# A change to a kernel

A Trainium2 kernel in raw Bass for eight cores. Each change is traced through the code before it is run; then its result is given, and at the end why.

## The inputs

From the reference program:

~~~python
kernel_name = 'mk_macaron_d1_jaxref_1024_869aa3'
def setup_inputs(seed: int = 0):
    np.random.seed(seed)
    _w = jnp.asarray
    def _L0_attn_setup():
        import jax, jax.numpy as jnp
        import numpy as np
        N_HEADS = 16
        HEAD_DIM = 64
        ROPE_BASE = 10000.0
        EPS = 1e-06
        def _rope_tables(T, hd, dtype):
            inv_freq = 1.0 / ROPE_BASE ** (jnp.arange(0, hd, 2, dtype=jnp.float32) / hd)
            freqs = jnp.arange(T, dtype=jnp.float32)[:, None] * inv_freq[None, :]
            cos = jnp.cos(freqs)[None, :, None, :].astype(dtype)
            sin = jnp.sin(freqs)[None, :, None, :].astype(dtype)
            return (cos, sin)
        def _apply_rope(x, cos, sin):
            d = x.shape[-1] // 2
            x1, x2 = (x[..., :d], x[..., d:])
            return jnp.concatenate([x1 * cos + x2 * sin, -x1 * sin + x2 * cos], axis=-1)
        key = jax.random.key(seed)
        k1, k2, k3, k4 = jax.random.split(key, 4)
        B, T, C = (4, 1024, 1024)
        x = jax.random.normal(k1, (B, T, C), dtype=jnp.float32)
        W_qkv = jax.random.normal(k2, (3 * C, C), dtype=jnp.float32) * (1.0 / np.sqrt(C))
        W_out = jax.random.normal(k3, (C, C), dtype=jnp.float32) * (1.0 / np.sqrt(C))
        hyp_k = jnp.exp(jax.random.normal(k4, (1, N_HEADS, 1, 1), dtype=jnp.float32))
        return {'x': x, 'W_qkv': W_qkv, 'W_out': W_out, 'hyp_k': hyp_k}
    _L0_attn_in = _L0_attn_setup()
    def _L0_ffn_setup():
        import jax, jax.numpy as jnp
        import numpy as np
        B, S, H, E, K, I = (4, 2048, 1024, 8, 2, 4096)
        GATE_EPS = 1e-06
        LN_EPS = 1e-05
        key = jax.random.key(seed)
        k0, k1, k2, k3 = jax.random.split(key, 4)
        x = jax.random.normal(k0, (B, S, H), jnp.float32)
        gate_w = jax.random.normal(k1, (E, H), jnp.float32) * np.float32(np.sqrt(2.0 / (H + E)))
        expert_bias = jnp.zeros((E,), jnp.float32)
        w_up = jax.random.normal(k2, (E, I, H), jnp.float32) * np.float32(np.sqrt(2.0 / (H + I)))
        w_down = jax.random.normal(k3, (E, H, I), jnp.float32) * np.float32(np.sqrt(2.0 / (H + I)))
        return {'x': x, 'gate_w': gate_w, 'expert_bias': expert_bias, 'w_up': w_up, 'w_down': w_down}
    _L0_ffn_in = _L0_ffn_setup()
    _d = {
        "L0_attn_x": _L0_attn_in["x"],
        "L0_attn_W_qkv": _L0_attn_in["W_qkv"],
        "L0_attn_W_out": _L0_attn_in["W_out"],
        "L0_attn_hyp_k": _L0_attn_in["hyp_k"],
        "L0_ffn_gate_w": _L0_ffn_in["gate_w"],
        "L0_ffn_expert_bias": _L0_ffn_in["expert_bias"],
        "L0_ffn_w_up": _L0_ffn_in["w_up"],
        "L0_ffn_w_down": _L0_ffn_in["w_down"],
    }
    _x0 = _d["L0_attn_x"]
    _d["L0_attn_x"] = jax.random.normal(jax.random.fold_in(jax.random.key(seed), 1), (8, 2048, 1024), dtype=_x0.dtype)
    del _x0
    return _d
~~~

## The kernel

This version passes the check below. Parts that the changes do not touch are left out, as marked.

~~~python
import numpy as np
from contextlib import ExitStack
import ml_dtypes
import concourse.bass as bass
import concourse.mybir as mybir
from concourse.bass_utils import run_bass_kernel_spmd
F32 = mybir.dt.float32
BF16 = mybir.dt.bfloat16
I32 = mybir.dt.int32
U32 = mybir.dt.uint32
AF = mybir.ActivationFunctionType
ALU = mybir.AluOpType
AX = mybir.AxisListType.X
T, C, II, E, NH, HD = 2048, 1024, 4096, 8, 16, 64
NJ, NM, NJB = 16, 8, 4
NT = 39
NSL = NT * 128
NG = 10
NP = 20
NU = 16
LN_EPS = 1e-5
# ... lines 22 to 27 stand in the diff
    "cst", "cst_t", "cst_n", "cst_mm", "cst_v",
    "xl0", "xl1", "xl2", "ln_mv", "ln_nb", "ln_out", "tr_pe", "tr_ev", "ln_ab",
    "gate_mm", "gate_sh", "gate_ex", "gate_A", "rt_mm", "rt_slot", "rt_tab",
    "zero", "xs_zero", "scat", "xsl0", "xsl1", "xsl2", "xsl3", "xt_mm", "xt_ev", "xt_ea",
    "wl0", "wl1", "wl2", "w_cv", "w_ca",
    "up_mm", "gelu", "th_mm", "h_ev", "hst0", "hst1",
    "hl0", "hl1", "hl2", "dn_mm", "dn_ev", "yst0", "yst1", "yst2", "yst3",
    "cg0", "cg1", "cg2", "o_mv", "o_rs", "cb_t", "cb_xa", "cb_st0", "cb_st1", "cb_st2",
# ... lines 36 to 42 stand in the diff
    "opst0", "opst1", "opst2",
)
class Own:
    def __init__(self, eng, sem):
        self.eng, self.sem, self.n = eng, sem, 0
    def done(self, inst):
        self.n += 1
        inst.then_inc(self.sem, 1)
    def wait(self):
        if self.n:
            self.eng.wait_ge(self.sem, self.n)
def build_nc():
    nc = bass.Bass("TRN2", target_bir_lowering=False,
                   detect_race_conditions=False)
    def ext(name, shape, dtype=F32):
        return nc.dram_tensor(name, shape, dtype, kind="ExternalInput").ap()
    x_d = ext("x", [T, C])
# ... lines 60 to 64 left out
    eb_d = ext("eb", [1, E])
    hyp_d = ext("hyp", [1, NH])
    kcmap_d = ext("kcmap", [128, 4])
    crep_d = ext("crep", [128, T], BF16)
    srep_d = ext("srep", [128, T], BF16)
# ... lines 70 to 75 left out
    y_d = nc.dram_tensor("y", [T, C], F32, kind="ExternalOutput").ap()
    xA_d = nc.dram_tensor("xA", [T, C], F32, kind="Internal").ap()
    xB_d = nc.dram_tensor("xB", [T, C], F32, kind="Internal").ap()
    xs_d = nc.dram_tensor("xs", [NSL, C], BF16, kind="Internal").ap()
    ys_d = nc.dram_tensor("ys", [NSL, C], BF16, kind="Internal").ap()
    qk_d = nc.dram_tensor("qk", [NH, 2, HD + 1, T], BF16, kind="Internal").ap()
    rd_d = nc.dram_tensor("rd", [NH * NJB, 512], F32, kind="Internal").ap()
    h_d = nc.dram_tensor("h", [NU, 128, 40 * 256], BF16, kind="Internal").ap()
    wqkvT_r = wqkvT_d.rearrange("(m p) f -> p m f", p=128)
    wqkvT_r4 = wqkvT_d.rearrange("(m p) (h d) -> p m h d", p=128, d=HD)
    woutT_r = woutT_d.rearrange("(m p) c -> p m c", p=128)
    gwT_r = gwT_d.rearrange("(m p) e -> p m e", p=128)
    SB_BASE = 16896
    def SBA(name, shape, dtype, offset):
        return nc.alloc_sbuf_tensor_at(name, shape, dtype, offset=offset + SB_BASE)
    lnxT = SBA("lnxT", [128, NM * T], BF16, offset=0)
# ... lines 92 to 117 stand in the diff
    XT = SBA("xT", [128, NT * 1024], BF16, offset=0)
    YAC = SBA("yac", [128, NT * 512], F32, offset=0)
    WU = [[SBA(f"wu{i}_{m}", [128, 2048], BF16, offset=81920 + 32768 * i + 4096 * m)
           for m in range(8)] for i in range(2)]
    WQ = [[SBA(f"wq{i}_{q}", [128, 4096], BF16, offset=81920 + 32768 * i + 8192 * q)
           for q in range(4)] for i in range(2)]
    W_ADDR = SB_BASE + 81920
    def weight_piece(u, k):
        if u < NU:
            return WU[u % 2][k][:, :]
        return WQ[u % 2][k // 2][:, (k % 2) * 2048:(k % 2 + 1) * 2048]
# ... lines 129 to 136 left out
    CG = [[SBA(f"cg{i}_{k}", [128, 1024], BF16, offset=155648 + 4096 * i + 2048 * k)
# ... lines 138 to 148 left out
    CREPS = SBA("creps", [128, T], BF16, offset=F0)
    SREPS = SBA("sreps", [128, T], BF16, offset=F0 + 4096)
    IDEN = SBA("iden_s", [128, 128], BF16, offset=F0 + 8192)
    BLKD = SBA("blkd_s", [128, 128], BF16, offset=F0 + 8448)
    ONES = SBA("ones_s", [128, 128], F32, offset=F0 + 8704)
    CONSTS = SBA("consts", [128, 64], F32, offset=F0 + 9216)
    KCMAP = SBA("kcmap_s", [128, 4], F32, offset=F0 + 9472)
# ... lines 156 to 173 left out
    OBB = [SBA(f"obb{i}", [128, 1], F32, offset=F0 + 12096 + 32 * i) for i in range(4)]
# ... lines 175 to 178 left out
    PP = [nc.alloc_psum_tensor(f"pp{i}", [128, 1024], F32) for i in range(4)]
    PB = [PP[i // 2][:, 512 * (i % 2):512 * (i % 2) + 512] for i in range(8)]
    PT = PB[7][:, :].bitcast(BF16)
    PTB = [PT, PB[5][:, :].bitcast(BF16)]
    THB = [PB[4 + i][:, :].bitcast(BF16) for i in range(4)]
    BIAS_LNEPS = CBIAS[:, 0:1]
    BIAS_NEG1 = CBIAS[:, 1:2]
    BIAS_ATTEPS = CBIAS[:, 2:3]
    BIAS_LNHALF = CBIAS[:, 3:4]
    def batch(b):
        h, k = b // 10, b % 10
        Jq = (0, 1, 1, 2, 2, 2, 3, 3, 3, 3)[k]
        sub = k - (0, 1, 3, 6)[Jq]
# ... lines 192 to 197 stand in the diff
        if b < 0 or b >= NBAT or b % 10 not in (0, 2, 5, 9):
            return None
        return 4 * (b // 10) + (0, 2, 5, 9).index(b % 10)
    def ntile(g):
        return min(4, NT - 4 * g)
    def dma_done(n, ring, slot):
        assert n % ring == slot
        return 16 * (n // ring + 1)
    def sync_prog(e, S):
        def load(dst, src, sem):
            e.dma_start(out=dst, in_=src).then_inc(sem, 16)
        def piece(f, u, k):
# ... lines 210 to 213 left out
            load(STG[n % 3][:, :], src[:, k * 2048:(k + 1) * 2048], S[f"wl{n % 3}"])
        def experts(f):
# ... lines 216 to 220 left out
            for t in range(NT):
# ... lines 222 to 224 left out
                load(XROW[x % 4][:, :], xs_d[t * 128:(t + 1) * 128, :], S[f"xsl{x % 4}"])
            for u in range(2 * NU):
# ... lines 227 to 232 left out
                for g in range(NG):
# ... lines 234 to 246 left out
                    e.dma_start(
                        out=bass.AP(HT[r % 3], 0, [[2048, 128], [1024, 2], [1, w]]),
# ... lines 249 to 252 left out
        def combine(c):
            e.wait_ge(S["dn_mm"], (c + 1) * NU * NT)
            for j in range(NJ + 3):
                jj = c * 16 + j
                if j >= 3:
                    e.wait_ge(S["cb_xa"], jj - 2)
                    e.dma_start(out=(xA_d if c == 0 else y_d)[(j - 3) * 128:(j - 2) * 128, :],
                                in_=POOL[(j - 3) % 3][:, :]).then_inc(S[f"cb_st{(j - 3) % 3}"], 16)
                if j < NJ:
# ... lines 262 to 266 left out
                    load(POOL[j % 3][:, :],
                         (x_d if c == 0 else xB_d)[j * 128:(j + 1) * 128, :], S[f"cxl{j % 3}"])
        for dst, src in ((CREPS[:, :], crep_d), (SREPS[:, :], srep_d), (IDEN[:, :], iden_d),
                         (BLKD[:, :], blkd_d), (ONES[:, :], ones_d), (KCMAP[:, :], kcmap_d),
                         (HROW[0:1, 0:NH], hyp_d), (EBR[0:1, :], eb_d),
                         (TRI[:, :], tri_d), (CNT[:, :], cnt_d), (TRM[:, :], trm_d),
                         (POOL[3][:, 0:64], gwT_r[:, :, :])):
            load(dst, src, S["cst"])
        for j in range(NJ):
            if j >= 3:
                e.wait_ge(S["ln_out"], j - 2)
            load(POOL[j % 3][:, :], x_d[j * 128:(j + 1) * 128, :], S[f"xl{j % 3}"])
# ... lines 279 to 285 left out
        for i in range(16):
            m, G = i // 2, i % 2
            if i >= 2:
                e.wait_ge(S["wv_cast"], i - 1)
            load(POOL[i % 2][:, 0:512],
                 wqkvT_r[:, m, 2 * C + G * 512: 2 * C + (G + 1) * 512], S[f"wvld{i % 2}"])
        def qk_weights(b):
            g, side = b // 2, b % 2
            for hf in range(2):
                if b:
                    e.wait_ge(S["qk_cast"], 2 * (b - 1) + hf + 1)
                for hh in range(4):
# ... lines 298 to 330 stand in the diff
            e.wait_ge(S["at_rc"], a + 1)
            load(rd_d[a].rearrange("(p f) -> p f", p=128), RSI[a % 2][:, :], S[f"rd{a % 2}"])
            e.wait_ge(S[f"rd{a % 2}"], dma_done(a, 2, a % 2))
            if a >= 2:
# ... lines 335 to 345 stand in the diff
            if j >= 3:
                e.wait_ge(S["op_xb"], 2 * (j - 2))
                e.dma_start(out=xB_d[(j - 3) * 128:(j - 2) * 128, :],
                            in_=POOL[(j - 3) % 3][:, :]).then_inc(S[f"opst{(j - 3) % 3}"], 16)
            if j < NJ:
                if j >= 3:
                    e.wait_ge(S[f"opst{j % 3}"], 16 * (j // 3))
                    e.wait_ge(S["ln_out"], 32 + j - 2)
                load(POOL[j % 3][:, :], xA_d[j * 128:(j + 1) * 128, :], S[f"opl{j % 3}"])
        experts(1)
# ... lines 356 to 372 left out
    def unit_free_wait(e, S, f, u):
        if u >= 2 + NU:
            e.wait_ge(S["dn_mm"], (f * NU + u - NU - 1) * NT)
        elif u >= 2:
            e.wait_ge(S["up_mm"], (f * NU + u - 1) * NP)
        elif f == 1:
            e.wait_ge(S["dn_mm"], NU * NT)
    def pe_prog(e, S):
        free = {}
        def wait_bank(b):
            if b in free:
                e.wait_ge(S[free[b][0]], free[b][1])
        def transposes(k, src):
# ... lines 386 to 388 left out
            for m in range(NM):
# ... lines 390 to 392 left out
        def gate(f):
            e.wait_ge(S["tr_ev"], 16 if f == 0 else 48)
            e.wait_ge(S["cst_v"], 1)
            for j in range(NJ):
                for m in range(NM):
                    i = e.matmul(PB[6][:, j * 8:(j + 1) * 8],
                                 lnxT[:, m * T + j * 128: m * T + j * 128 + 128],
                                 GWB[:, m * 8:(m + 1) * 8],
                                 start=(m == 0), stop=(m == NM - 1))
            i.then_inc(S["gate_mm"], 1)
            e.wait_ge(S["gate_A"], f + 1)
            e.matmul(PB[0][:, 0:128], TRI[:, 0:128], GAB[:, :], start=True, stop=True)
            e.matmul(PB[0][:, 128:256], TRI[:, 128:256], GAB[:, :], start=True,
                     stop=True).then_inc(S["rt_mm"], 1)
        def experts(f):
            e.wait_ge(S["rt_tab"], f + 1)
            for t in range(NT):
# ... lines 410 to 414 left out
                for m in range(NM):
# ... lines 416 to 419 left out
            regs = [e.alloc_register(f"tile{f}_{t}") for t in range(NT)]
            for t in range(NT):
                e.reg_load(regs[t], ETAB[0:1, t:t + 1])
            def tile_matmuls(t, out, stationary, w_tiles, w_base, w_step):
                col = e.snap(regs[t], min_val=0, max_val=1792)
                n = len(stationary)
                for k in range(n):
                    i = e.matmul(out, stationary[k], w_tiles[k][..., bass.ds(col, 256)],
# ... lines 428 to 446 left out
            for u in range(NU):
                cast_wait(e, S, f * 256 + u * 8 + 7)
                for p in range(NP):
# ... lines 450 to 452 left out
                    for i_t in range(min(2, NT - 2 * p)):
                        t = 2 * p + i_t
                        i = tile_matmuls(
                            t, PB[q % 4][:, i_t * 256:(i_t + 1) * 256],
                            [XT[:, t * 1024 + m * 128: t * 1024 + m * 128 + 128]
                             for m in range(NM)],
                            [WU[u % 2][m].ap() for m in range(NM)],
# ... lines 460 to 465 left out
            for v in range(NU):
                cast_wait(e, S, f * 256 + (NU + v) * 8 + 7)
                for g in range(NG):
                    r = (f * NU + v) * NG + g
                    e.wait_ge(S[f"hl{r % 3}"], dma_done(r, 3, r % 3))
                    for i_t in range(ntile(g)):
# ... lines 472 to 475 left out
                        i = tile_matmuls(
                            t, PB[n % 8][:, :],
# ... lines 478 to 487 left out
        e.matmul(PB[0][:, 0:48], ONES[0:1, 0:128], HROW[0:1, 0:48], start=True, stop=True)
        e.matmul(PB[0][:, 64:72], ONES[0:1, 0:128], EBR[0:1, :], start=True,
# ... lines 490 to 496 left out
            transposes(16 + j, LNB[j % 2][:, :])
        e.wait_ge(S["wv_cast"], 16)
        e.wait_ge(S["tr_ev"], 32)
        for i_v in range(32):
            j, G, bank = i_v // 2, i_v % 2, i_v % 4
            wait_bank(bank)
            for m in range(NM):
                i = e.matmul(PB[bank][:, :],
                             lnxT[:, m * T + j * 128: m * T + j * 128 + 128],
                             WVBF[:, m * 1024 + G * 512: m * 1024 + (G + 1) * 512],
# ... lines 507 to 550 stand in the diff
        def values(b):
            h, Jq, jk0, widths = batch(b)
            a = 4 * h + Jq
            if jk0 == 0 and a >= 2:
                e.wait_ge(S["at_ev"], a - 1)
            e.wait_ge(S["at_E"], b + 1)
            if b == last_batch(a):
                e.wait_ge(S["at_M"], 4 * (a + 1))
            at = 0
            for v in range(4):
                jk, w = jk0 + v, widths[v]
                v0 = jk * 132 + (h % 2) * 66
                i = e.matmul(PB[4 + a % 2][0:HD + 1, 512 - w:512], VP[h // 2][:, v0:v0 + HD + 1],
                             EB[b % 3][:, at:at + w], start=(jk == 0),
                             stop=(jk == 4 * Jq + 3))
                at += w
            i.then_inc(S["at_av"], 1)
# ... lines 568 to 575 stand in the diff
            for G in range(2):
                bank = (j * 2 + G) % 5
                if 2 * j + G >= 5:
                    wait_bank(bank)
                for m in range(NM):
                    i = e.matmul(PB[bank][:, :],
                                 OT[m][:, j * 128:(j + 1) * 128],
                                 WOUTB[:, m * 1024 + G * 512: m * 1024 + (G + 1) * 512],
                                 start=(m == 0), stop=(m == NM - 1))
                i.then_inc(S["op_mm"], 1)
                free[bank] = ("op_xb", 2 * j + G + 1)
# ... lines 587 to 591 left out
    def dve_prog(e, S):
        own = Own(e, S["dve"])
        def row_stats(src, bn, mv, nm, sem):
            own.done(e.bn_stats(out=bn[:, 0:6], in_=src[:, 0:512]))
            own.done(e.bn_stats(out=bn[:, 6:12], in_=src[:, 512:1024]))
            own.wait()
            own.done(e.bn_aggr(out=mv[:, :], in_=bn[:, :]))
# ... lines 599 to 604 left out
        def evict_transposes(k):
            j = k % 16
            e.wait_ge(S["tr_pe"], k + 1)
            e.tensor_copy(out=bass.AP(lnxT, j * 128, [[NM * T, 128], [T, NM], [1, 128]]),
                          in_=PTB[k % 2]).then_inc(S["tr_ev"], 1)
        def bc_e(ap):
            return bass.AP(ap, 0, [[ap.shape[1], 128], [1, 16], [0, 8]])
        def bc_j(ap, col=0):
            return bass.AP(ap, col, [[ap.shape[1], 128], [0, 16], [1, 8]])
        def je(ap, col=0):
            return bass.AP(ap, col, [[ap.shape[1], 128], [8, 16], [1, 8]])
        def psum_je(i, col):
            return bass.AP(PP[i], col, [[1024, 128], [8, 16], [1, 8]])
        def step(inst):
            own.done(inst)
            own.wait()
        def gate(f):
# ... lines 622 to 642 left out
            own.done(e.reduce_sum(out=sall[:, :], in_=je(ex), axis=AX))
# ... lines 644 to 647 left out
            own.done(e.tensor_mul(out=W12[:, 0:16], in0=m1[:, :], in1=rd[:, :]))
            own.done(e.tensor_mul(out=W12[:, 16:32], in0=m2[:, :], in1=rd[:, :]))
            own.done(e.memset(GC[0][:, 0:64], 0.0))
            own.done(e.memset(GC[1][:, 0:64], 0.0))
            e.wait_ge(S["rt_mm"], f + 1)
            step(e.tensor_copy(out=GC[0][:, 64:192], in_=PB[0][:, 128:256]))
# ... lines 654 to 656 left out
            thr = bass.AP(CNT, 0, [[80, 128], [0, 8], [1, 32]])
            cnt = bass.AP(GC[0], 184, [[192, 128], [1, 8], [0, 32]])
            g832 = bass.AP(G32, 0, [[320, 128], [32, 8], [1, 32]])
            own.done(e.memset(GE[0][:, 0:4], 0.0))
            own.done(e.memset(GE[1][:, 0:4], 0.0))
# ... lines 662 to 671 left out
            own.done(e.reduce_sum(out=k1[:, :], in_=je(oh1), axis=AX))
            step(e.tensor_mul(out=oh2[:, :], in0=oh2[:, :], in1=pos[:, :]))
            step(e.reduce_sum(out=k2[:, :], in_=je(oh2), axis=AX))
            own.done(e.tensor_copy(out=SLOT[:, 0:16], in_=k1[:, :]))
            e.tensor_copy(out=SLOT[:, 16:32], in_=k2[:, :]).then_inc(S["rt_slot"], 1)
            g408 = bass.AP(G32, 0, [[320, 128], [8, 40], [1, 8]])
            step(e.tensor_tensor(out=g408, in0=bass.AP(ends, 4, [[12, 128], [0, 40], [1, 8]]),
                                 in1=bass.AP(CNT, 40, [[80, 128], [1, 40], [0, 8]]),
# ... lines 680 to 684 left out
            own.done(e.tensor_scalar(out=A1[:, :], in0=LR[:, :], scalar1=0.5, scalar2=1.0,
# ... lines 686 to 694 left out
        def experts(f):
# ... lines 696 to 713 left out
            for v in range(NU):
                c = v % 8
                for t in range(NT):
# ... lines 717 to 721 left out
                    if c == 0:
                        i = e.tensor_copy(out=y, in_=PB[n % 8][:, :])
                    elif c < 7:
                        i = e.tensor_add(out=y, in0=PB[n % 8][:, :], in1=y)
                    else:
# ... lines 727 to 729 left out
                        i = e.tensor_add(out=YO[o % 4][:, :], in0=PB[n % 8][:, :], in1=y)
                    i.then_inc(S["dn_ev"], 1)
        def combine(c):
# ... lines 733 to 745 left out
            def result(j):
                jj = c * 16 + j
                e.wait_ge(S["cb_t"], jj + 1)
                xr = POOL[j % 3][:, :]
# ... lines 750 to 752 left out
                if c == 0:
                    e.wait_ge(S["cb_xa"], jj + 1)
                    ln_stats(16 + j, POOL[j % 3])
# ... lines 756 to 766 left out
        e.tensor_copy(out=CONSTS[:, 0:48], in_=PB[0][:, 0:48])
        e.tensor_copy(out=EBR[:, :], in_=PB[0][:, 64:72])
        e.tensor_copy(out=GWB[:, :], in_=POOL[3][:, 0:64]).then_inc(S["cst_v"], 1)
        for j in range(NJ):
            e.wait_ge(S[f"xl{j % 3}"], dma_done(j, 3, j % 3))
            ln_stats(j, POOL[j % 3])
# ... lines 773 to 776 left out
        e.wait_ge(S["cst_v"], 1)
        gate(0)
        experts(0)
        combine(0)
        for i in range(16):
            m, G = i // 2, i % 2
            e.wait_ge(S[f"wvld{i % 2}"], 16 * (i // 2 + 1))
            e.tensor_copy(out=WVBF[:, m * 1024 + G * 512: m * 1024 + (G + 1) * 512],
                          in_=POOL[i % 2][:, 0:512]).then_inc(S["wv_cast"], 1)
        def qk_cast(b):
# ... lines 787 to 799 stand in the diff
            if r >= 2:
                e.wait_ge(S["rope_rr"], r - 1)
            own.done(e.tensor_mul(out=t1, in0=x1, in1=cs))
            own.done(e.tensor_mul(out=t2, in0=x2, in1=sn))
            own.done(e.tensor_mul(out=t3, in0=x2, in1=cs))
            own.done(e.tensor_mul(out=t4, in0=x1, in1=sn))
            if r >= 3:
                e.wait_ge(S[f"qks{r % 3}"], 48 * (r // 3))
                e.wait_ge(S["rope_sq"], r - 2)
            own.wait()
            if side == 0:
                own.done(e.tensor_add(out=r1, in0=t1, in1=t2))
                own.wait()
                e.tensor_sub(out=r2, in0=t3, in1=t4).then_inc(S["rope_rr"], 1)
            else:
                own.done(e.scalar_tensor_tensor(out=r1, in0=t1, scalar=-1.0, in1=t2,
                                                op0=ALU.mult, op1=ALU.subtract))
# ... lines 817 to 832 stand in the diff
                e.tensor_scalar(out=ZB[b % 4][:, c0:c1], in0=PP[n % 2][:, 0:c1 - c0],
                                scalar1=CONSTS[:, 16 + h:17 + h], scalar2=1.0 + ATT_EPS,
                                op0=ALU.mult, op1=ALU.max).then_inc(S["at_z"], 1)
            w = sum(widths)
            e.wait_ge(S["at_z"], 2 * b + 2)
            if b >= 2:
                e.wait_ge(S["at_u"], b - 1)
            e.tensor_mul(out=TB[b % 2][:, 0:w], in0=ZB[b % 4][:, 0:w],
                         in1=ZB[b % 4][:, 0:w]).then_inc(S["at_sq"], 1)
        def summed(b):
            h, Jq, jk0, widths = batch(b)
            w = sum(widths)
            e.wait_ge(S["at_u1"], b + 1)
            e.scalar_tensor_tensor(out=ZB[b % 4][:, 0:w], in0=TB[b % 2][:, 0:w],
                                   scalar=CONSTS[:, h:h + 1], in1=ZB[b % 4][:, 0:w],
                                   op0=ALU.max, op1=ALU.add).then_inc(S["at_u"], 1)
        def masked(a):
            b = last_batch(a)
            e.wait_ge(S["at_E"], b + 1)
            for at in (0, 512, 896, 1152):
                t = EB[b % 3][:, at:at + 128]
                e.tensor_mul(out=t, in0=t, in1=TRM[:, :]).then_inc(S["at_M"], 1)
        def strip_out(a):
            e.wait_ge(S["at_av"], last_batch(a) + 1)
            if a >= 3:
                e.wait_ge(S["at_ot"], a - 2)
            e.tensor_copy(out=AVS[a % 3][:, :],
                          in_=PB[4 + a % 2][0:HD + 1, :]).then_inc(S["at_ev"], 1)
        def strip_inverse(a):
            e.wait_ge(S[f"rs{a % 2}"], dma_done(a, 2, a % 2))
            if a >= 2:
                e.wait_ge(S[f"rd{a % 2}"], dma_done(a - 2, 2, a % 2))
            e.reciprocal(out=RSI[a % 2][:, :], in_=RS[a % 2][:, :]).then_inc(S["at_rc"], 1)
        def strip_scaled(a):
            h, Jq = a // 4, a % 4
            p0 = 64 * (h % 2)
            e.wait_ge(S[f"rb{a % 2}"], dma_done(a, 2, a % 2))
            e.tensor_mul(out=OT[h // 2][p0:p0 + 64, Jq * 512:(Jq + 1) * 512],
                         in0=AVS[a % 3][0:HD, :], in1=RB[a % 2][:, :]).then_inc(S["at_ot"], 1)
        for b in range(NBAT + 7):
            if strip_ending(b - 4) is not None:
                masked(strip_ending(b - 4))
            if b < NBAT:
                bounded(b)
            if 1 <= b <= NBAT:
                summed(b - 1)
            if strip_ending(b - 4) is not None:
                strip_out(strip_ending(b - 4))
            if strip_ending(b - 5) is not None:
# ... lines 882 to 891 stand in the diff
                e.wait_ge(S["op_mm"], 2 * j + G + 1)
                e.tensor_add(out=POOL[j % 3][:, G * 512:(G + 1) * 512],
                             in0=PB[(j * 2 + G) % 5][:, :],
                             in1=POOL[j % 3][:, G * 512:(G + 1) * 512]).then_inc(S["op_xb"], 1)
            e.wait_ge(S["op_xb"], 2 * j + 2)
            ln_stats(32 + j, POOL[j % 3])
            if j >= 2:
                evict_transposes(32 + j - 2)
        evict_transposes(46)
        evict_transposes(47)
# ... lines 902 to 904 left out
    def act_prog(e, S):
        own = Own(e, S["act"])
        def act(dst, src, func, **kw):
            return e.activation(out=dst, in_=src, func=func, **kw)
        def ln_rows(k, src, dst, r, nb):
            e.wait_ge(S["ln_mv"], k + 1)
            own.done(act(TL[k % 4][:, :], MV[k % 4][:, 1:2], AF.Ln, bias=BIAS_LNEPS))
            own.wait()
            own.done(act(r, TL[k % 4][:, :], AF.Exp, scale=-0.5))
# ... lines 914 to 916 left out
            act(dst, src, AF.Identity, bias=nb, scale=r).then_inc(S["ln_out"], 1)
# ... lines 918 to 927 left out
        def experts(f):
# ... lines 929 to 932 left out
            for u in range(NU):
                for p in range(NP):
# ... lines 935 to 939 left out
                    act(GEL[q % 3][:, 0:w], PB[q % 4][:, 0:w], AF.Gelu).then_inc(S["gelu"], 1)
# ... lines 941 to 962 left out
        def combine(c):
            def scales(j):
# ... lines 965 to 968 left out
                own.done(act(OTL[j % 4][:, :], OMV[j % 4][:, 1:2], AF.Ln, bias=BIAS_LNEPS))
                own.wait()
                own.done(act(ORS[j % 4][:, :], OTL[j % 4][:, :], AF.Exp, scale=-0.5,
                             bias=BIAS_LNHALF))
                own.wait()
                act(OBB[j % 4][:, :], ORS[j % 4][:, :], AF.Identity, scale=ONM[j % 4][:, :],
                    bias=HB1[:, j:j + 1]).then_inc(S["o_rs"], 1)
                e.wait_ge(S["o_rs"], jj + 1)
                e.wait_ge(S[f"cxl{j % 3}"], 16 * (c * blocks_of(j % 3) + j // 3 + 1))
                act(POOL[j % 3][:, :], POOL[j % 3][:, :], AF.Identity, scale=A1[:, j:j + 1],
                    bias=OBB[j % 4][:, :]).then_inc(S["cb_t"], 1)
            e.wait_ge(S["ln_ab"], c + 1)
            for j in range(NJ + 1):
                if j < NJ:
                    scales(j)
                if c == 0 and j:
# ... lines 985 to 988 left out
                    ln_rows(k, POOL[(j - 1) % 3][:, :], LNB[(j - 1) % 2][:, :],
# ... lines 990 to 992 left out
        own.done(act(HROW[0:1, 48:64], HROW[0:1, 0:16], AF.Ln))
        own.wait()
        own.done(act(HROW[0:1, 32:48], HROW[0:1, 48:64], AF.Exp, scale=0.5))
        own.done(act(HROW[0:1, 16:32], HROW[0:1, 48:64], AF.Exp, scale=-1.0))
        act(HROW[0:1, 0:16], HROW[0:1, 48:64], AF.Exp, scale=-0.5).then_inc(S["cst_t"], 1)
        e.wait_ge(S["zero"], 1)
        e.dma_start(out=xs_d.rearrange("(t p) c -> p t c", p=128),
                    in_=bass.AP(ZT, 0, [[1024, 128], [0, NT], [1, 1024]])
                    ).then_inc(S["xs_zero"], 16)
        for j in range(NJ):
            ln_rows(j, POOL[j % 3][:, :], LNROWS[:, j * C:(j + 1) * C],
                    LR[:, j:j + 1], LB[:, j:j + 1])
        gate(0)
        experts(0)
        combine(0)
        e.wait_ge(S["ones"], 8)
        for i in range(32):
            j, G = i // 2, i % 2
            e.wait_ge(S["v_mm"], i + 1)
            for k in range(4):
                dst = bass.AP(VP[4 * G + k], j * 132, [[NJ * 132, 128], [66, 2], [1, 64]])
# ... lines 1014 to 1027 stand in the diff
                e.wait_ge(S["at_sq"], b + 1)
                act(t, t, AF.Ln, bias=BIAS_NEG1).then_inc(S["at_l1"], 1)
            if 1 <= b <= NBAT:
                h1, w1 = batch(b - 1)[0], sum(batch(b - 1)[3])
                z1 = ZB[(b - 1) % 4][:, 0:w1]
                e.wait_ge(S["at_u"], b)
                act(z1, z1, AF.Ln).then_inc(S["at_l2"], 1)
            if b < NBAT:
                e.wait_ge(S["at_l1"], b + 1)
                act(t, t, AF.Exp, scale=0.5).then_inc(S["at_u1"], 1)
            if 1 <= b <= NBAT:
                e.wait_ge(S["at_l2"], b)
                act(z1, z1, AF.Ln, scale=CONSTS[:, 32 + h1:33 + h1],
                    bias=BIAS_ATTEPS).then_inc(S["at_l3"], 1)
            if b >= 2:
                w2 = sum(batch(b - 2)[3])
                e.wait_ge(S["at_r"], b - 1)
                if b >= 5:
                    e.wait_ge(S["at_av"], b - 4)
                act(EB[(b - 2) % 3][:, 0:w2], ZB[(b - 2) % 4][:, 0:w2],
                    AF.Exp).then_inc(S["at_E"], 1)
# ... lines 1049 to 1054 stand in the diff
        gate(1)
        experts(1)
        combine(1)
    def pool_prog(e, S):
        def scatter(f):
            e.wait_ge(S["rt_slot"], f + 1)
            e.wait_ge(S["ln_out"], 16 if f == 0 else 48)
            if f == 0:
                e.wait_ge(S["xs_zero"], 16)
            else:
                e.wait_ge(S["xt_mm"], NT)
            for j in range(NJ):
                for k in range(2):
                    e.indirect_dma_start(
                        out=xs_d, out_offset=bass.IndirectOffsetOnAxis(
# ... lines 1070 to 1072 left out
        def gather(c):
            for i in range(4):
                e.wait_ge(S[f"yst{i}"], 16 * yst_of(i, c))
            for j in range(NJ):
                if j >= 3:
                    e.wait_ge(S["o_mv"], c * 16 + j - 2)
                for k in range(2):
                    e.indirect_dma_start(
                        out=CG[j % 3][k][:, :], out_offset=None, in_=ys_d,
                        in_offset=bass.IndirectOffsetOnAxis(
                            ap=SLOT[:, k * 16 + j:k * 16 + j + 1], axis=0)
                        ).then_inc(S[f"cg{j % 3}"], 16)
        for i, value in enumerate((LN_EPS, -1.0, ATT_EPS, float(np.log(0.5)))):
            e.memset(CBIAS[:, i:i + 1], value).then_inc(S["cb"], 1)
        e.memset(ZT[:, :], 0.0).then_inc(S["zero"], 1)
        scatter(0)
# ... lines 1089 to 1095 stand in the diff
            if r >= 2:
                e.wait_ge(S["rope_mm"], r - 1)
            e.tensor_mul(out=q1, in0=r1, in1=r1).then_inc(S["sq_own"], 1)
# ... lines 1099 to 1104 stand in the diff
        S = {s: stack.enter_context(nc.semaphore(s)) for s in SEM_NAMES}
        block = stack.enter_context(nc.Block())
        @block.sync
        def _(e):
            sync_prog(e, S)
        @block.tensor
        def _(e):
            pe_prog(e, S)
        @block.vector
        def _(e):
            dve_prog(e, S)
        @block.scalar
        def _(e):
            act_prog(e, S)
        @block.gpsimd
        def _(e):
            pool_prog(e, S)
    return nc
def _host_constants():
    inv_freq = 1.0 / (10000.0 ** (np.arange(0, HD, 2, dtype=np.float64) / HD))
    pos = np.arange(T, dtype=np.float64)
# ... lines 1126 to 1128 left out
    crep = np.empty((128, T), np.float32)
    srep = np.empty((128, T), np.float32)
# ... lines 1131 to 1146 left out
def kernel(L0_attn_x, L0_attn_W_qkv, L0_attn_W_out, L0_attn_hyp_k,
# ... lines 1148 to 1155 left out
    wqkvT = np.ascontiguousarray(np.asarray(L0_attn_W_qkv, np.float32).T)
    woutT = np.ascontiguousarray(np.asarray(L0_attn_W_out, np.float32).T)
    gwT = np.ascontiguousarray(np.asarray(L0_ffn_gate_w, np.float32).T)
    eb = np.asarray(L0_ffn_expert_bias, np.float32).reshape(1, E)
    hyp = np.asarray(L0_attn_hyp_k, np.float32).reshape(1, NH)
# ... lines 1161 to 1165 left out
    shared = dict(wup=wup, wdn=wdn, wqkvT=wqkvT, woutT=woutT, gwT=gwT,
                  eb=eb, hyp=hyp, kcmap=kcmap, **_host_constants())
# ... lines 1168 to 1170 left out
~~~

## The check

Each version is built for the chip and then run in the instruction-level simulator with its race detector on. The run must end, and the outputs must be finite and agree with the reference within bounds. A version can fail by a data race, a semaphore race, a deadlock, NaN or inf, wrong values, a read of memory that it has not written, or a refusal by the build. The simulator fills memory that was never written with NaN and refuses most reads of bytes that still belong to an earlier tile.

## Change 1, to the kernel above

~~~diff
--- before.py
+++ after.py
@@ -22,6 +22,7 @@
 GATE_EPS = 1e-6
 ATT_EPS = 1e-6
 AW_CLAMP = 60.0
+NR = 64
 NBAT = 160
 SEM_NAMES = (
     "dve", "act", "cb",
@@ -36,7 +37,7 @@
     "cxl0", "cxl1", "cxl2",
     "wvld0", "wvld1", "wv_cast", "ones", "v_mm", "v_ev",
     "qkld0", "qkld1", "qk_cast", "qk_mm", "rope_rr", "sq_own", "rope_sq", "rope_mm", "rope_q",
-    "qks0", "qks1", "qks2", "qt0", "qt1", "qt2",
+    "qks0", "qks1", "qks2", "qt0", "qt1",
     "at_sc", "at_z", "at_sq", "at_l1", "at_u1", "at_u", "at_l2", "at_l3", "at_r",
     "at_E", "at_M", "at_av", "at_ev", "rs0", "rs1", "at_rc", "rd0", "rd1", "rb0", "rb1", "at_ot",
     "wold0", "wold1", "wo_cast", "opl0", "opl1", "opl2", "op_mm", "op_xb",
@@ -92,26 +93,26 @@
     VP = [SBA(f"vp{i}", [128, NJ * 132], BF16, offset=32768 + 4224 * (i + 1)) for i in range(8)]
     OT = [SBA(f"ot{i}", [128, T], BF16, offset=32768 + 4224 * i) for i in range(8)]
     WVBF = SBA("wvbf", [128, NM * 1024], BF16, offset=70784)
-    RQ = [[SBA(f"rq{i}_{k}", [128, 512], BF16, offset=87168 + 2048 * i + 1024 * k)
+    ZB = [SBA(f"zb{i}", [128, 2048], F32, offset=70784 + 8192 * i) for i in range(4)]
+    TB = [SBA(f"tb{i}", [128, 2048], F32, offset=103552 + 8192 * i) for i in range(2)]
+    EB = [SBA(f"eb{i}", [128, 2048], BF16, offset=119936 + 4096 * i) for i in range(3)]
+    QTS = [SBA(f"qts{i}", [HD + 1, T], BF16, offset=132224 + 8192 * i) for i in range(2)]
+    KTS = [SBA(f"kts{i}", [HD + 1, T], BF16, offset=136320 + 8192 * i) for i in range(2)]
+    AVS = [SBA(f"avs{i}", [HD + 1, 512], F32, offset=148608 + 2048 * i) for i in range(3)]
+    RB = [SBA(f"rb{i}", [HD, 512], F32, offset=154752 + 2048 * i) for i in range(2)]
+    RS = [SBA(f"rs{i}", [128, 4], F32, offset=158848 + 32 * i) for i in range(2)]
+    RSI = [SBA(f"rsi{i}", [128, 4], F32, offset=158912 + 32 * i) for i in range(2)]
+    RT = [[SBA(f"rt{i}_{k}", [128, 256], F32, offset=158976 + 4096 * i + 1024 * k)
+           for k in range(4)] for i in range(2)]
+    WQK = [[SBA(f"wqk{i}_{k}", [128, 1024], BF16, offset=167168 + 4096 * i + 2048 * k)
+            for k in range(2)] for i in range(2)]
+    RQ = [[SBA(f"rq{i}_{k}", [128, 256], BF16, offset=175360 + 1024 * i + 512 * k)
            for k in range(2)] for i in range(3)]
-    Q0 = [SBA(f"q0{i}", [128, 512], BF16, offset=93312 + 1024 * i) for i in range(3)]
-    SQ = [[SBA(f"sq{i}_{k}", [128, 512], BF16, offset=96384 + 3072 * i + 1024 * k)
+    Q0 = [SBA(f"q0{i}", [128, 256], BF16, offset=178432 + 512 * i) for i in range(3)]
+    SQ = [[SBA(f"sq{i}_{k}", [128, 256], BF16, offset=180224 + 1536 * i + 512 * k)
            for k in range(3)] for i in range(2)]
-    RT = [[SBA(f"rt{i}_{k}", [128, 512], F32, offset=102528 + 8192 * i + 2048 * k)
-           for k in range(4)] for i in range(2)]
-    WQK = [[SBA(f"wqk{i}_{k}", [128, 1024], BF16, offset=118912 + 4096 * i + 2048 * k)
-            for k in range(2)] for i in range(2)]
-    LQ = [SBA(f"lq{i}", [128, 512], F32, offset=127104 + 2048 * i) for i in range(2)]
-    QTS = [SBA(f"qts{i}", [HD + 1, T], BF16, offset=131328 + 8192 * i) for i in range(3)]
-    KTS = [SBA(f"kts{i}", [HD + 1, T], BF16, offset=135424 + 8192 * i) for i in range(3)]
-    ZB = [SBA(f"zb{i}", [128, 2048], F32, offset=8192 * i) for i in range(4)]
-    TB = [SBA(f"tb{i}", [128, 2048], F32, offset=70784 + 8192 * i) for i in range(2)]
-    EB = [SBA(f"eb{i}", [128, 2048], BF16, offset=87168 + 4096 * i) for i in range(3)]
-    AVS = [SBA(f"avs{i}", [HD + 1, 512], F32, offset=99456 + 2048 * i) for i in range(3)]
-    RB = [SBA(f"rb{i}", [HD, 512], F32, offset=105600 + 2048 * i) for i in range(2)]
-    RS = [SBA(f"rs{i}", [128, 4], F32, offset=109696 + 32 * i) for i in range(2)]
-    RSI = [SBA(f"rsi{i}", [128, 4], F32, offset=109760 + 32 * i) for i in range(2)]
-    WOUTB = SBA("woutb", [128, NM * 1024], BF16, offset=155904)
+    LQ = [SBA(f"lq{i}", [128, 256], F32, offset=183296 + 1024 * i) for i in range(2)]
+    WOUTB = SBA("woutb", [128, NM * 1024], BF16, offset=158976)
     LNROWS = SBA("lnrows", [128, NJ * C], BF16, offset=114688)
     E0 = 180224
     POOL = [SBA(f"pool{i}", [128, 1024], F32, offset=E0 + 4096 * i) for i in range(4)]
@@ -192,6 +193,13 @@
         return h, Jq, 4 * sub, (512, 384, 256, 128) if sub == Jq else (512,) * 4
     def last_batch(a):
         return 10 * (a // 4) + (0, 2, 5, 9)[a % 4]
+    def step_at(b):
+        if b < 0 or b >= 120 or b % 2 or b % 40 >= 32:
+            return None
+        return 16 * (b // 40 + 1) + b % 40 // 2
+    def set_cast_at(b):
+        r = step_at(b + 3)
+        return r // 8 if r is not None and r % 8 == 0 and r > 16 else None
     def halves(widths):
         return ((0, widths[0] + widths[1]), (widths[0] + widths[1], sum(widths)))
     def strip_ending(b):
@@ -298,33 +306,18 @@
                     src = wqkvT_r4[:, :, side * NH + 4 * g + hh, hf * 32:(hf + 1) * 32]
                     dst = bass.AP(POOL[2 + hf], hh * 32, [[1024, 128], [128, 8], [1, 32]])
                     load(dst, src, S[f"qkld{hf}"])
-        qk_weights(0)
-        for b in range(8):
-            g, side = b // 2, b % 2
-            if b + 1 < 8:
-                qk_weights(b + 1)
-            for J in range(NJB):
-                r = b * 4 + J
-                hs, ts = slice(4 * g, 4 * g + 4), slice(J * 512, (J + 1) * 512)
-                e.wait_ge(S["rope_rr"], r + 1)
-                for k in range(2):
-                    load(qk_d[hs, side, 32 * k:32 * k + 32, ts],
-                         RQ[r % 3][k][:, :], S[f"qks{r % 3}"])
-                e.wait_ge(S["rope_q"], r + 1)
-                load(qk_d[hs, side, HD, ts],
-                     bass.AP(Q0[r % 3], 0, [[32 * 512, 4], [1, 512]]), S[f"qks{r % 3}"])
         def head(h):
-            if h >= 3:
-                e.wait_ge(S["at_av"], 10 * (h - 2))
-            load(QTS[h % 3][:, :], qk_d[h, 0], S[f"qt{h % 3}"])
-            load(KTS[h % 3][:, :], qk_d[h, 1], S[f"qt{h % 3}"])
-        for i in range(3):
-            e.wait_ge(S[f"qks{i}"], 48 * len(range(i, 32, 3)))
-        for h in range(3):
-            head(h)
-        for m in range(2):
-            e.wait_ge(S["wv_cast"], 16)
-            load(POOL[m % 2][:, :], woutT_r[:, m, :], S[f"wold{m % 2}"])
+            if h >= 2:
+                e.wait_ge(S["at_av"], 10 * (h - 1))
+            if h % 4 == 0:
+                for i in range(3):
+                    e.wait_ge(S[f"qks{i}"], 48 * len(range(i, 16 * (h // 4 + 1), 3)))
+            load(QTS[h % 2][:, :], qk_d[h, 0], S[f"qt{h % 2}"])
+            load(KTS[h % 2][:, :], qk_d[h, 1], S[f"qt{h % 2}"])
+        for b in range(4):
+            qk_weights(b)
+        head(0)
+        head(1)
         for a in range(NH * NJB):
             e.wait_ge(S["at_ev"], a + 1)
             load(RS[a % 2][:, :], AVS[a % 3][HD:HD + 1, :], S[f"rs{a % 2}"])
@@ -335,11 +328,17 @@
                 e.wait_ge(S["at_ot"], a - 1)
             load(RB[a % 2][:, :], bass.AP(rd_d.tensor, a * 512, [[0, HD], [1, 512]]),
                  S[f"rb{a % 2}"])
-            if a % 4 == 3 and a // 4 + 3 < NH:
-                head(a // 4 + 3)
-        for m in range(2, NM):
-            e.wait_ge(S["wo_cast"], m - 1)
-            load(POOL[m % 2][:, :], woutT_r[:, m, :], S[f"wold{m % 2}"])
+            if a % 4 == 1 and a > 4 and a // 4 + 1 < NH:
+                head(a // 4 + 1)
+            if a in (6, 15, 22, 31):
+                qk_weights(4 + (6, 15, 22, 31).index(a))
+            if 48 <= a < 56:
+                m = a - 48
+                if m < 2:
+                    e.wait_ge(S["qk_cast"], 16)
+                else:
+                    e.wait_ge(S["wo_cast"], m - 1)
+                load(POOL[2 + m % 2][:, :], woutT_r[:, m, :], S[f"wold{m % 2}"])
         e.wait_ge(S["wo_cast"], 8)
         e.wait_ge(S["qk_cast"], 16)
         for j in range(NJ + 3):
@@ -507,44 +506,50 @@
                              start=(m == 0), stop=(m == NM - 1))
             i.then_inc(S["v_mm"], 1)
             free[bank] = ("v_ev", i_v + 1)
+        def project(r):
+            b, J = r // 8, r % 8
+            out = PB[r % 4] if r < 16 else PB[6]
+            e.wait_ge(S["qk_cast"], 2 * (b + 1))
+            if r < 4:
+                wait_bank(r)
+            elif r < 16:
+                e.wait_ge(S["rope_rr"], r - 3)
+            elif r > 16:
+                e.wait_ge(S["rope_rr"], r)
+            for hf in range(2):
+                for m in range(NM):
+                    i = e.matmul(out[:, hf * 256:(hf + 1) * 256],
+                                 WQK[b % 2][hf][:, m * 128:(m + 1) * 128],
+                                 lnxT[:, m * T + J * 256: m * T + (J + 1) * 256],
+                                 start=(m == 0), stop=(m == NM - 1))
+            i.then_inc(S["qk_mm"], 1)
         def rope_sums(r):
             e.wait_ge(S["rope_sq"], r + 1)
-            if r >= 2:
-                e.wait_ge(S["rope_q"], r - 1)
-            e.matmul(PB[4 + r % 2][:, :], BLKD[:, :], SQ[r % 2][2][:, :], start=True,
+            if r:
+                e.wait_ge(S["rope_q"], r)
+            e.matmul(PB[7][:, 0:256], BLKD[:, :], SQ[r % 2][2][:, :], start=True,
                      stop=True).then_inc(S["rope_mm"], 1)
-        for r in range(32):
-            b, J = r // 4, r % 4
-            e.wait_ge(S["qk_cast"], 2 * (b + 1))
-            for hf in range(2):
-                bank = 2 * (r % 2) + hf
-                wait_bank(bank)
-                for m in range(NM):
-                    i = e.matmul(PB[bank][:, :], WQK[b % 2][hf][:, m * 128:(m + 1) * 128],
-                                 lnxT[:, m * T + J * 512: m * T + (J + 1) * 512],
-                                 start=(m == 0), stop=(m == NM - 1))
-                free[bank] = ("rope_rr", r + 1)
-            i.then_inc(S["qk_mm"], 1)
+        for r in range(16):
+            project(r)
             if r:
                 rope_sums(r - 1)
-        rope_sums(31)
+        rope_sums(15)
         def scores(b):
             h, Jq, jk0, widths = batch(b)
             if b % 10 == 0:
-                e.wait_ge(S[f"qt{h % 3}"], 32 * (h // 3 + 1))
+                e.wait_ge(S[f"qt{h % 2}"], 32 * (h // 2 + 1))
             for half in range(2):
                 n = 2 * b + half
                 if n >= 2:
                     e.wait_ge(S["at_z"], n - 1)
                 elif n == 0:
-                    e.wait_ge(S["rope_rr"], 32)
-                    e.wait_ge(S["rope_q"], 32)
+                    e.wait_ge(S["rope_rr"], 16)
                 at = 0
                 for v in (2 * half, 2 * half + 1):
                     jk, w = jk0 + v, widths[v]
                     i = e.matmul(PP[n % 2][:, at:at + w],
-                                 KTS[h % 3][:, jk * 128:(jk + 1) * 128],
-                                 QTS[h % 3][:, (Jq + 1) * 512 - w:(Jq + 1) * 512],
+                                 KTS[h % 2][:, jk * 128:(jk + 1) * 128],
+                                 QTS[h % 2][:, (Jq + 1) * 512 - w:(Jq + 1) * 512],
                                  start=True, stop=True)
                     at += w
                 i.then_inc(S["at_sc"], 1)
@@ -568,8 +573,12 @@
         for b in range(NBAT + 4):
             if b < NBAT:
                 scores(b)
+            if step_at(b) is not None:
+                project(step_at(b))
             if b >= 4:
                 values(b - 4)
+            if step_at(b - 3) is not None:
+                rope_sums(step_at(b - 3))
         e.wait_ge(S["at_ot"], 64)
         e.wait_ge(S["wo_cast"], 8)
         for j in range(NJ):
@@ -787,13 +796,14 @@
             for hf in range(2):
                 e.wait_ge(S[f"qkld{hf}"], 64 * (b + 1))
                 if b >= 2:
-                    e.wait_ge(S["qk_mm"], 4 * (b - 1))
+                    e.wait_ge(S["qk_mm"], 8 * (b - 1))
                 e.tensor_copy(out=WQK[b % 2][hf][:, :],
                               in_=POOL[2 + hf][:, :]).then_inc(S["qk_cast"], 1)
         def rope(r):
-            side, J = (r // 4) % 2, r % 4
-            cs, sn = CREPS[:, J * 512:(J + 1) * 512], SREPS[:, J * 512:(J + 1) * 512]
-            x1, x2 = PB[2 * (r % 2)][:, :], PB[2 * (r % 2) + 1][:, :]
+            side, J = (r // 8) % 2, r % 8
+            cs, sn = CREPS[:, J * 256:(J + 1) * 256], SREPS[:, J * 256:(J + 1) * 256]
+            bank = PB[r % 4] if r < 16 else PB[6]
+            x1, x2 = bank[:, 0:256], bank[:, 256:512]
             t1, t2, t3, t4 = (t[:, :] for t in RT[r % 2])
             r1, r2 = (t[:, :] for t in RQ[r % 3])
             e.wait_ge(S["qk_mm"], r + 1)
@@ -817,16 +827,23 @@
                 own.wait()
                 e.tensor_sub(out=r2, in0=t4, in1=t3).then_inc(S["rope_rr"], 1)
         qk_cast(0)
-        for r in range(32):
-            if r % 4 == 0 and r // 4 + 1 < 8:
-                qk_cast(r // 4 + 1)
+        qk_cast(1)
+        for r in range(16):
             rope(r)
+        qk_cast(2)
+        def out_cast(m):
+            e.wait_ge(S[f"wold{m % 2}"], 16 * (m // 2 + 1))
+            if m == 0:
+                e.wait_ge(S["rope_rr"], NR)
+                e.wait_ge(S["qk_mm"], NR)
+            e.tensor_copy(out=WOUTB[:, m * 1024:(m + 1) * 1024],
+                          in_=POOL[2 + m % 2][:, :]).then_inc(S["wo_cast"], 1)
         def bounded(b):
             h, Jq, jk0, widths = batch(b)
             if b >= 4:
                 e.wait_ge(S["at_E"], b - 3)
             else:
-                e.wait_ge(S["qk_mm"], 32)
+                e.wait_ge(S["v_mm"], 32)
             for half, (c0, c1) in enumerate(halves(widths)):
                 n = 2 * b + half
                 e.wait_ge(S["at_sc"], n + 1)
@@ -882,10 +899,12 @@
                 strip_inverse(strip_ending(b - 5))
             if strip_ending(b - 6) is not None:
                 strip_scaled(strip_ending(b - 6))
-        for m in range(NM):
-            e.wait_ge(S[f"wold{m % 2}"], 16 * (m // 2 + 1))
-            e.tensor_copy(out=WOUTB[:, m * 1024:(m + 1) * 1024],
-                          in_=POOL[m % 2][:, :]).then_inc(S["wo_cast"], 1)
+            if step_at(b - 1) is not None:
+                rope(step_at(b - 1))
+            if set_cast_at(b) is not None:
+                qk_cast(set_cast_at(b))
+            if 126 <= b < 158 and b % 4 == 2:
+                out_cast((b - 126) // 4)
         for j in range(NJ):
             e.wait_ge(S[f"opl{j % 3}"], dma_done(j, 3, j % 3))
             for G in range(2):
@@ -1014,14 +1033,16 @@
                 v = act(dst, PB[i % 4][:, k * 128:(k + 1) * 128].rearrange(
                     "p (h d) -> p h d", h=2), AF.Identity)
             v.then_inc(S["v_ev"], 1)
-        for r in range(32):
+        def zeroth(r):
             e.wait_ge(S["rope_mm"], r + 1)
-            own.done(act(LQ[r % 2][:, :], PB[4 + r % 2][:, :], AF.Ln,
-                         bias=KCMAP[:, r // 8:r // 8 + 1]))
+            own.done(act(LQ[r % 2][:, :], PB[7][:, 0:256], AF.Ln,
+                         bias=KCMAP[:, r // 16:r // 16 + 1]))
             if r >= 3:
                 e.wait_ge(S[f"qks{r % 3}"], 48 * (r // 3))
             own.wait()
             act(Q0[r % 3][:, :], LQ[r % 2][:, :], AF.Exp, scale=0.5).then_inc(S["rope_q"], 1)
+        for r in range(16):
+            zeroth(r)
         for b in range(NBAT + 2):
             if b < NBAT:
                 t = TB[b % 2][:, 0:sum(batch(b)[3])]
@@ -1049,6 +1070,8 @@
             if 1 <= b <= NBAT:
                 e.wait_ge(S["at_l3"], b)
                 act(z1, z1, AF.Exp, scale=-1.0).then_inc(S["at_r"], 1)
+            if step_at(b - 3) is not None:
+                zeroth(step_at(b - 3))
         for j in range(NJ):
             ln_rows(32 + j, POOL[j % 3][:, :], LNROWS[:, j * C:(j + 1) * C],
                     LR[:, j:j + 1], LB[:, j:j + 1])
@@ -1089,7 +1112,14 @@
         gather(0)
         for i in range(8):
             e.memset(VP[i][:, :], 1.0).then_inc(S["ones"], 1)
-        for r in range(32):
+        def zeroth_out(r):
+            side, g = (r // 8) % 2, r // 16
+            e.wait_ge(S["rope_q"], r + 1)
+            e.dma_start(out=qk_d[4 * g:4 * g + 4, side, HD, r % 8 * 256:(r % 8 + 1) * 256],
+                        in_=bass.AP(Q0[r % 3], 0, [[32 * 256, 4], [1, 256]])
+                        ).then_inc(S[f"qks{r % 3}"], 16)
+        for r in range(NR):
+            side, g = (r // 8) % 2, r // 16
             q1, q2, qs = (t[:, :] for t in SQ[r % 2])
             r1, r2 = (t[:, :] for t in RQ[r % 3])
             e.wait_ge(S["rope_rr"], r + 1)
@@ -1099,6 +1129,14 @@
             e.tensor_mul(out=q2, in0=r2, in1=r2).then_inc(S["sq_own"], 1)
             e.wait_ge(S["sq_own"], 2 * r + 2)
             e.tensor_add(out=qs, in0=q1, in1=q2).then_inc(S["rope_sq"], 1)
+            for k in range(2):
+                e.dma_start(out=qk_d[4 * g:4 * g + 4, side, 32 * k:32 * k + 32,
+                                     r % 8 * 256:(r % 8 + 1) * 256],
+                            in_=RQ[r % 3][k][:, :]).then_inc(S[f"qks{r % 3}"], 16)
+            if r % 16:
+                zeroth_out(r - 1)
+            if r % 16 == 15:
+                zeroth_out(r)
         scatter(1)
         gather(1)
     with ExitStack() as stack:
~~~

### Trace

1. The diff, in order:
- `NR = 64`; `qt2` is dropped.
- The SBUF map from 70784 upward is redrawn: ZB, TB, EB, two QTS/KTS slots, AVS, RB, RS, RSI, RT, WQK, RQ, Q0, SQ, LQ and WOUTB. Rope tiles shrink to 256 columns.
- `step_at` and `set_cast_at` place 48 rope steps inside the attention loop.
- Sync: the q/k store loop goes, `head` uses two slots, and the strip loop gains `head`, `qk_weights` and `woutT` loads.
- PE: `project(r)` (banks 0-3, then PB[6]); `rope_sums` on PB[7].
- DVE: `rope`, `qk_cast` and `out_cast` enter the batch loop.
- ACT: `zeroth(r)` enters its loop.
- GpSimd: now issues the q/k stores on `qks`.

2. Space. ZB 70784-103552, TB to 119936, EB to 132224, QTS/KTS to 148608, AVS to 154752, RB to 158848, RS/RSI to 158976, RT to 167168, WQK to 175360, RQ to 178432, Q0 to 179968, SQ 180224-183296, LQ to 185344. Nothing goes past POOL, which starts at `E0 = 180224`; SQ and LQ lie over POOL[0] and the first KiB of POOL[1]. WOUTB, 158976 + 16384 = 175360, lies exactly over RT and WQK.

3. Does SQ or LQ meet a live POOL[0] or POOL[1]? Before: the wv loads are consumed by DVE's `wv_cast` copies, which stand ahead of `rope(0)` on DVE, and SQ follows `rope_rr`. After: `opl` loads follow `head(12)`, which waits for all 64 rows of `qks`; each third increment of a row follows `rope_q`, which follows `rope_mm`. During attention the weights use only POOL[2] and POOL[3]. Ordered on both sides.

4. Does WOUTB overwrite RT or WQK in use? `step_at` ends at b = 110 with r = 48 + 15 = 63, and `rope(63)` runs at b = 111. `out_cast(0)` at b = 126 waits `rope_rr` 64 and `qk_mm` 64. Closed.

5. Do the early rope steps advance? `rope(3)` waits `qks0` at 48, which needs `zeroth_out(0)`; GpSimd issues that at r = 1. At r = 15 both 14 and 15 go out, so r = 16 starts with none owed. Sync's `qk_weights(3)` waits `qk_cast` 5 and 6, given by `qk_cast(2)` after `rope(15)`, which needs no later sync load. `project(16)` at b = 0 waits `qk_cast` 6, which is met. PB[6] reuse waits `rope_rr` r; PB[7] reuse waits `rope_q` r.

6. Are the later weight sets in time? `qk_cast(4)` runs at b = 37 (step 32 is at b = 40); its load is at a = 6, whose last batch is 15, so it is issued after DVE b = 19. `qk_weights(5)` at a = 15 (last batch 39) needs `qk_cast` 10 from b = 37. `qk_weights(6)` at a = 22 (last batch 55) needs the cast at b = 53, and `qk_weights(7)` at a = 31 (last batch 79) the cast at b = 77. All precede their strip.

7. Do the heads arrive? `head(h)` is issued at a = 4(h-1) + 1, after DVE b = 10(h-1) + 6, and `scores(10h)` is later. `head(4)` at a = 13 needs rows up to 31; row 31 is projected at b = 30 and stored after ACT's b = 33, while a = 13 is reached after b = 36. Nothing in that chain waits on sync.

8. `woutT` loads. Sync, in the strip loop: `if 48 <= a < 56: m = a - 48`, with `e.wait_ge(S["wo_cast"], m - 1)` for m of 2 or more. DVE: `if 126 <= b < 158 and b % 4 == 2: out_cast((b - 126) // 4)`, so cast m is at b = 126 + 4m, and `wo_cast` reaches m - 1 after cast m - 2, at b = 118 + 4m. Can sync's stall at one strip starve DVE of the next strip's `rs` load? DVE needs strip a + 1 at b = `last_batch(a + 1)` + 5, in `strip_inverse`.

9. By hand:
- m = 2, a = 50: cast 0 at b = 126; strip 51 (last batch 129) is inverted at b = 134. Clear.
- m = 3, a = 51: cast 1 at b = 130; strip 52 (130) at b = 135. Clear.
- m = 4, a = 52: cast 2 at b = 134; strip 53 (132) at b = 137. Clear.
- m = 5, a = 53: cast 3 at b = 138; strip 54 (135) at b = 140. Clear.
- m = 6, a = 54: cast 4 at b = 142; strip 55 (139) at b = 144. Clear.
- m = 7, a = 55: `wo_cast` 6 is given by cast 5 at b = 146; strip 56 is h = 14, Jq = 0, last batch 140, inverted at b = 145. DVE reaches the need one trip before it gives the increment.

10. Is the cycle real? Sync at a = 55 stands on `wo_cast` at least 6. Only after it does a = 56 issue `load(RS[a % 2][:, :], AVS[a % 3][HD:HD + 1, :], S[f"rs{a % 2}"])`. DVE at b = 145 runs `strip_inverse(56)`: `e.wait_ge(S[f"rs{a % 2}"], dma_done(a, 2, a % 2))`, that is `rs0` at 16 · 29 = 464. Even strips 0 to 54 give 28 · 16 = 448, so strip 56's own load is required. Cast 5 stands behind this wait on the same in-order stream. Could sync see `wo_cast` 6 earlier? Casts 0 to 4 give 5, and `out_cast` is the only incrementer. Each waits for the other on every schedule.

11. Could sync already have passed a = 55? Cast 5 exists only at b = 146, so no timing helps. The old kernel cast `woutT` after the whole batch loop, with loads after the strip loop, which kept the two streams apart; the diff removes that separation.

12. Other places, briefly. ZB over WVBF is guarded for the first four batches by `v_mm` 32. The GpSimd stores read RQ after `rope_rr`, and RQ reuse waits `qks` at 48·(r // 3). What last occupied the low bytes of RT and EB in the expert phase depends partly on lines left out; nothing printed shows an unordered access.

13. Forecast: the printed waits leave sync at strip 55 and DVE at batch 145 waiting on each other, certain on every schedule. No earlier fault was established, so the run should stop in the late attention loop.

Verdict before the run: it deadlocks (chance of passing: 4 in 100).

### Result

The version deadlocked.

~~~text
DeadlockException: Deadlock detected!
simulate(): machine quiescent with 5 timeline(s) still parked — deadlock:
  Core 0: DVE waits for SP, SP waits for DVE.
  Core 0: DVE is stuck at I-76090 (EventSemaphore, just before kernel.py:882): rs0 (Sem200) is 448 and must be >= 464. SP I-1881 (DMACopy, kernel.py:216) would add 16, but comes 3 instructions after I-1878, where SP is stuck; 3 more instructions would add to it.
  Core 0: SP is stuck at I-1878 (EventSemaphore, just before kernel.py:216): wo_cast (Sem210) is 5 and must be >= 6. DVE I-76116 (TensorCopy, kernel.py:839) would add 1, but comes 26 instructions after I-76090, where DVE is stuck; 2 more instructions would add to it.
  Core 0: ACT is stuck at I-84485 (EventSemaphore, just before kernel.py:927): at_sq (Sem189) is 146 and must be >= 147. DVE I-76107 (TensorTensor, kernel.py:857) would add 1, but comes 17 instructions after I-76090, where DVE is stuck; 13 more instructions would add to it.
  Core 0: PL is stuck at I-87516 (EventSemaphore, just after kernel.py:1118): rt_slot (Sem122) is 1 and must be >= 2. DVE I-76652 (TensorCopy, kernel.py:685) would add 1, but comes 562 instructions after I-76090, where DVE is stuck.
  Core 0: PE is stuck at I-37712 (EventSemaphore, just before kernel.py:568): at_M (Sem197) is 228 and must be >= 232. DVE I-76096 (TensorTensor, kernel.py:871) would add 1, but comes 6 instructions after I-76090, where DVE is stuck; 27 more instructions would add to it.
~~~

## Trying a fix

Steps 8 to 11 found this cycle: SP holds at `wo_cast` 5 of 6 in strip 55, and DVE holds at `rs0` 448 of 464 in `strip_inverse(56)`, ahead of cast 5. One repair is to let the load of strip 56 go out first. Moving only the `m = 7` load to strip 56 does that and leaves the cast order alone.

~~~diff
--- before.py
+++ after.py
@@ -333,6 +333,6 @@
             if a in (6, 15, 22, 31):
                 qk_weights(4 + (6, 15, 22, 31).index(a))
-            if 48 <= a < 56:
-                m = a - 48
+            if a in (48, 49, 50, 51, 52, 53, 54, 56):
+                m = (48, 49, 50, 51, 52, 53, 54, 56).index(a)
                 if m < 2:
                     e.wait_ge(S["qk_cast"], 16)
~~~

Load 7 now follows the `rs`, `rd` and `rb` loads of strip 56. Its wait for `wo_cast` 6 ends with cast 5 at b = 146, one trip before strip 57 is inverted at b = 147, and cast 7 at b = 154 comes later. The loads for m below 7 keep their places. No buffer moves. The margin is one trip, and the final phases, which the deadlock hid, remain the larger risk. Chance of passing: 82 in 100.

The patched version passed the check.

The run confirms that the cycle at strip 55 is gone and that the simulator met no fault in the phases it hid; the patched version was not run on a chip. The patch cures the fault and keeps the loads and casts inside the attention loops. It gives up only load 7's place in strip 55. By the counts, cast 5 at b = 144 would also break the cycle (not run).

## Why change 1 failed

The rule comes from the code and the message: each stream is in order, and a wait must not stand ahead of the step that feeds its producer. Before the change SP's strip loop held no wait for `wo_cast`, and DVE cast `woutT` only after its batch loop, so no cast could stand between two strips that both streams needed.

A chip would hang too: the Trainium skill's page on debugging hangs lists an unsatisfiable set of semaphore waits as a cause.

The trace in hindsight. The forecast was right. Steps 8 to 10 decided it; their batches and counts recount exactly, and the message shows the same two waits.

Step 1 is loose in saying that the strip loop gains `head` loads: the old loop already called `head(a // 4 + 3)`, and of the heads only `head(2)` is new there. Nothing in the forecast rests on it.

Step 11 is false in "with loads after the strip loop": the old code issued `for m in range(2)` before that loop, so only six of eight came after.

Step 7 is false in "Nothing in that chain waits on sync": `rope(31)` at b = 31 stands behind `strip_inverse` waits for SP's `rs` loads, up to strip 10 at b = 30. Those loads precede strip 13, so its conclusion holds.

Step 12 partly rests on left-out lines. The pass of the patched version settles no more than that the simulator met no fault in the rest of the change.

To carry over. When a prefetch and its consumer are threaded into two in-order streams that already feed each other, tabulate for every index the trip at which each wait is met against the trip at which the other stream next needs this one, in both directions and through the last index.
